# A change to a kernel

A Trainium2 kernel in raw Bass. Each change is traced through the code before it is run; then its result is given, and at the end why.

## The inputs

From the reference program:

~~~python
kernel_name = 'mk_gnn_ffn_d2_gnn_r8_9b8a14'
~~~

The reference program's inputs, by name, type and shape:

~~~text
x: float32 [1250, 512]
src: int32 [40000]
dst: int32 [40000]
L0_gnn_Ws_self: float32 [3, 512, 512]
L0_gnn_Ws_neigh: float32 [3, 512, 512]
L0_gnn_bs: float32 [3, 512]
L0_ffn_gate_w: float32 [16, 512]
L0_ffn_expert_bias: float32 [16]
L0_ffn_shared_gate_up: float32 [1024, 512]
L0_ffn_shared_down: float32 [512, 512]
L0_ffn_expert_gate_up: float32 [16, 1024, 512]
L0_ffn_expert_down: float32 [16, 512, 512]
L1_gnn_norm1_g: float32 [512]
L1_gnn_norm1_b: float32 [512]
L1_gnn_norm2_g: float32 [512]
L1_gnn_norm2_b: float32 [512]
L1_gnn_W_conv: float32 [512, 512]
L1_gnn_b_conv: float32 [512]
L1_gnn_Wq: float32 [512, 512]
L1_gnn_Wk: float32 [512, 512]
L1_gnn_Wv: float32 [512, 512]
L1_gnn_Wo: float32 [512, 512]
L1_gnn_proj: float32 [256, 64]
L1_ffn_input_patterns: float32 [256, 512]
L1_ffn_process_input_weights: float32 [1024, 256]
L1_ffn_process_values: float32 [1024, 256]
L1_ffn_output_input_weights: float32 [256, 256]
L1_ffn_output_patterns: float32 [256, 512]
~~~

## The kernel

This version passes the check below. Parts that the changes do not touch are left out, as marked.

~~~python
from contextlib import ExitStack
import concourse.bass as bass
import concourse.mybir as mybir
F32 = mybir.dt.float32
F32R = mybir.dt.float32r
BF16 = mybir.dt.bfloat16
FP16 = mybir.dt.float16
I32 = mybir.dt.int32
U32 = mybir.dt.uint32
ALU = mybir.AluOpType
ACT = mybir.ActivationFunctionType
AX = mybir.AxisListType
N_TOK, D = 1250, 512
TP = 125
NT = N_TOK // TP
KD = D // 128
# ... lines 17 to 55 left out
    def up(self):
        self.n += 1
        return 1
def build(nc, a):
    with ExitStack() as ctx:
        def sb(name, shape, dt=F32):
            return ctx.enter_context(nc.sbuf_tensor("sb_" + name, shape, dt))[:]
        def sem(name):
            return ctx.enter_context(nc.semaphore(name))
# ... lines 65 to 68 left out
        x_res = sb("x_res", [TP, NT, D])
# ... lines 70 to 73 left out
        htok, htok_r = sb_twice("htok", [TP, NT, D])
        htok_flat = htok.rearrange("p t n -> p (t n)")
        hT_conv, hT_conv_r = sb_twice("hT_conv", [128, KD * N_TOK + KD * D])
        hT = hT_conv[:, 0:KD * N_TOK].rearrange("p (k n) -> p k n", k=KD)
        w_conv = hT_conv[:, KD * N_TOK:].rearrange("p (k n) -> p k n", k=KD)
        z_reg, z_reg_r = sb_twice("z_reg", [128, NT * D])
        w_reg, w_reg_r = sb_twice("w_reg", [128, 2, 6 * 1024])
        w_conv_flat = w_conv.rearrange("p k n -> p (k n)")
        blk = sb("blk", [128, 3584])
        ident = sb("ident", [128, 128])
# ... lines 84 to 91 left out
        z_last = sb("z_last", [TP, D], F32R)
# ... lines 93 to 110 left out
        before = sb("before", [TP, TP], BF16)
# ... lines 112 to 119 left out
        psum = ctx.enter_context(nc.psum_tensor("psum", [128, 8, 512], F32))
        rows_dram = nc.dram_tensor("rows", [N_TOK, D], F32).ap()
        list_dram = nc.dram_tensor("slot_tokens", [N_SLOTS, 1], I32).ap()
        outs_dram = nc.dram_tensor("slot_outs", [N_SLOTS, D], F32).ap()
# ... lines 124 to 130 left out
        dst_f, neg_lo, key0, key, gap = (blk[0:TP, 1536 + n * ECH:1536 + (n + 1) * ECH] for n in range(5))
        sq_lo = [blk[0:TP, 3136 + n * 188:3136 + (n + 1) * 188].bitcast(BF16)[:, 0:3 * TP].rearrange(
# ... lines 133 to 146 left out
        TAIL = D - KD * TP
        self_tail = w_conv_flat[0:TP, 1928:1928 + NT * TAIL].rearrange("p (t n) -> p t n", t=NT)
        deg_row = blk[0:1, 1536:1536 + N_TOK]
        above = [v[0:TP].bitcast(BF16)[:, 0:N_TOK] for v in (w_conv_flat[:, 0:625], blk[:, 2800:3425])]
        w_flat = w_reg.rearrange("p s n -> p (s n)")
        w_gnn = w_flat.rearrange("p (m k n) -> p m k n", m=6, k=KD)
        bias_rows = blk[0:TP, 0:N_GNN * D].rearrange("p (l d) -> p l d", d=D)
        self_sum = blk[0:TP, 1536:2560].rearrange("p (l d) -> p l d", d=D)
        node_row = blk[0:TP, 2560:3584].rearrange("p (r d) -> p r d", d=D)
        normed = w_reg[0:TP, 1, 0:4 * D].rearrange("p (r n) -> p r n", r=4)
        HALF_T = NT // 2
        z_hi_rows = [z_reg_r[0:TP, i * D:(i + 1) * D] for i in range(NT)]
        z_lo_rows = [htok_r[:, i, :] for i in range(NT)]
        count_ring = [hT_conv_r[0:TP, KD * N_TOK + n * HALF_T * TP:KD * N_TOK + (n + 1) * HALF_T * TP] for n in range(3)]
        rt = blk[0:TP, 16:16 + 2400]
        zero_list = blk[:, 2600:2600 + N_SLOTS // 128].bitcast(I32)
        zero_rows = blk[:, 2660:3172]
# ... lines 164 to 197 left out
        tab_i = blk[0:1, 3230:3230 + TAB].bitcast(I32)
        shared_steps = [(o, w, f) for o, w in TOK_CHUNKS for f in range(KD)]
        xg = blk[:, 0:512]
        xgT = blk[:, 512:1024].rearrange("p (k n) -> p k n", k=KD)
        hid = blk[:, 1024:1536]
        hidT = blk[:, 1536:2048].rearrange("p (k n) -> p k n", k=KD)
        silg = blk[:, 2048:2560].rearrange("p (h n) -> p h n", h=2)
        y_blk = blk[:, 2560:3072]
        idx_all = blk[:, 3072:3072 + UNITS - PER_BLOCK + 1].bitcast(I32)
        idx = blk[:, 3228:3229].bitcast(I32)
        LAST_SLOT = 2
        a_slots = (1, 0)
        def expert_slot(slot):
            return w_reg[:, slot, :] if slot < LAST_SLOT else hT_conv[:, 0:6 * 1024]
        def expert_views(slot):
            w = expert_slot(slot)
            return (w[:, 0:W_UP].rearrange("p (k n) -> p k n", k=KD),
                    w[:, W_UP:].rearrange("p (k n) -> p k n", k=KD))
# ... lines 216 to 223 stand in the diff
        ones_w = blk[:, 3076:3201]
        half = blk[:, 3202:3204]
        s3 = blk[:, 3204:3584]
        qk = [w_reg[:, 0, 2048 + n * 1024:3072 + n * 1024].rearrange("p (f n) -> p f n", f=KD) for n in range(2)]
        qf = w_reg[:, 0, 4096:5120].rearrange("p (r t m) -> p r t m", r=2, t=2)
        kf = w_reg[:, 0, 5120:6144].rearrange("p (r t m) -> p r t m", r=2, t=2)
        qfT = w_reg[:, 1, 1040:1552].rearrange("p (m n) -> p m n", m=2)
        conv_lo_rows = [w_reg_r[0:TP, 1, 1552 + i * D:1552 + (i + 1) * D] for i in range(NT - 2)] + [
            sil_r.rearrange("p h n -> p (h n)")[0:TP, 0:D], z_last]
        conv_ring = [hT_conv_r[0:TP, n * HALF_T * TP:(n + 1) * HALF_T * TP] for n in range(4)]
        v_ext = w_reg[:, 1, 0:1040].rearrange("p (t h d) -> p t h d", t=2, h=HEADS)
        attnT = w_reg[:, 0, 4096:6096].rearrange("p (k n) -> p k n", k=KD)
        sq = [w_reg[:, 1, 2576 + n * 1024:3600 + n * 1024].rearrange("p (f n) -> p f n", f=KD) for n in range(2)]
        h_attn = w_reg[0:TP, 0, 2048:4096].rearrange("p (t d) -> p t d", d=D)
        diag = s3[:, 0:32].rearrange("p (q t h) -> p q t h", q=2, t=2)
        k_max = s3[:, 32:40]
        k_max8, k_diag = s3[0:HEADS, 40:41], s3[0:HEADS, 41:49]
        ones8 = s3[0:HEADS, 49:177]
        k_bias = s3[:, 180:196].rearrange("p (t h) -> p t h", t=2)
        q_max = s3[:, 196:212].rearrange("p (t h) -> p t h", t=2)
        q_bias = s3[:, 212:228].rearrange("p (t h) -> p t h", t=2)
        rden = s3[:, 228:244].rearrange("p (t h) -> p t h", t=2)
        bst = s3[:, 250:322].rearrange("p (k c s) -> p k c s", k=KD, c=3)
        bmv = s3[:, 322:330].rearrange("p (k s) -> p k s", k=KD)
# ... lines 248 to 256 stand in the diff
        inv_root_m = M_FEAT ** -0.5
        w_pv = w_conv_flat.rearrange("p (k n) -> p k n", n=D_PV)
        w_oi_flat = z_reg[:, 2500:3012]
        w_oi_r = w_oi_flat.rearrange("p (k n) -> p k n", k=2)
        w_pi = w_reg[:, 0, 2048:4096].rearrange("p (k n) -> p k n", k=2)
        w_ip = w_reg[:, 0, 4096:5120].rearrange("p (k n) -> p k n", k=KD)
        w_op = w_reg[:, 0, 5120:6144].rearrange("p (k n) -> p k n", k=2)
        actsT = z_reg[:, 0:2 * N_TOK].rearrange("p (k n) -> p k n", k=2)
# ... lines 265 to 274 left out
        ch = blk[0:TP, 0:400]
# ... lines 276 to 281 left out
        bad_i = blk[0:1, 400:400 + NT].bitcast(I32)
        ones_col = blk[0:TP, 420:421]
        top_s = blk[0:TP, 424:432]
        ld_edges, ld_x, ld_w0, ld_w1, ld_router = (sem("ld_" + n) for n in ("edges", "x", "w0", "w1", "router"))
        ld_shared_up, ld_shared_down = (sem("ld_shared_" + n) for n in ("up", "down"))
        ld_up = [sem(f"ld_slot{n}_up") for n in range(3)]
        ld_down = [sem(f"ld_slot{n}_down") for n in range(3)]
        ld_wconv, ld_qkv, ld_wo, ld_proj, ld_norms, ld_last, ld_values = (
            sem("ld_" + n) for n in ("wconv", "qkv", "wo", "proj", "norms", "last", "values"))
        rows_stored = [sem(f"rows_stored{n}") for n in range(4)]
        list_zeroed, outs_filled, list_scattered = (sem(n) for n in ("list_zeroed", "outs_filled", "list_scattered"))
        ld_take = [sem(f"ld_take{r}") for r in range(NT)]
        out_stored = sem("out_stored")
        v_own, g_own = (sem(n) for n in ("vector_own", "pool_own"))
        edge_pool, edge_vec, dst_turned, runs_spread = (
            sem(n) for n in ("edge_pool", "edge_vec", "dst_turned", "runs_spread"))
        IDENT, IOTAS, WIN_IOTA, TURNS, A_ZERO = 2, 4, 5, 7, 8
        CONSTS, DST_F, NEG_LO, KEY0, REACH, KEY = 5, 6, 7, 8, 11, 13
        lo_squared, lo_ready, hot_ready, adj_mm, adj_added = (
            sem(n) for n in ("lo_squared", "lo_ready", "hot_ready", "adj_mm", "adj_added"))
        adj_whole, above_seen, flag_mm, flag_ready = (
            sem(n) for n in ("adj_whole", "above_seen", "flag_mm", "flag_ready"))
        deg_mm, deg_in, deg_turned, self_in, bias_added = (
            sem(n) for n in ("deg_mm", "deg_in", "deg_turned", "self_in", "bias_added"))
        ln_moments, ln_std, ln_out = (sem(n) for n in ("ln_moments", "ln_std", "ln_out"))
        turned, hT_in = sem("turned"), sem("hT_in")
        z_mm, z_hi, z_lo = (sem(n) for n in ("z_mm", "z_hi", "z_lo"))
        counts_in, half_mm = (sem(n) for n in ("counts_in", "half_mm"))
        self_mm, neigh_mm, self_added, node_sum, x_gnn = (
            sem(n) for n in ("self_mm", "neigh_mm", "self_added", "node_sum", "x_gnn"))
        route_pool, route_pe, route_act, route_vec = (sem("route_" + n) for n in ("pool", "pe", "act", "vec"))
# ... lines 313 to 316 left out
        gate_mm, up_mm, sil_ready, hid_s_ready, down_mm, x_shared = (
            sem(n) for n in ("gate_mm", "up_mm", "sil_ready", "hid_s_ready", "down_mm", "x_shared"))
        s_pass, s_idx, s_col, s_row, s_out = (
            sem(n) for n in ("gather_may_go", "idx_in", "idx_column", "rows_in", "block_out"))
        s_xt, s_xe, s_gu, s_sil, s_hid, s_ht, s_he, s_dn, s_y = (sem(n) for n in (
            "x_turned", "x_copied", "gate_up", "silu", "hidden", "hid_turned", "hid_copied", "down", "block_y"))
        slot_free, stored, experts_over, take_added = (
            sem(n) for n in ("slot_free", "blocks_stored", "experts_over", "take_added"))
        qkv_mm, qk_in, v_in, sq_ready = (sem(n) for n in ("qkv_mm", "qk_in", "v_in", "sq_ready"))
        prep_pe, prep_vec, bn_var, bn_std, xn_ready = (
            sem(n) for n in ("prep_pe", "prep_vec", "bn_var", "bn_std", "xn_ready"))
        XN_COEF = KD + 1
        DIAG_MM, KM_MM, KMAX_TURNED, K_BIAS_MM = 1, 9, 10, 11
        MEAN_W, HALF, V_ONES, DIAG, KM_READ, K_MAX8, K_DIAG, K_BIAS = 1, 4, 5, 6, 14, 15, 17, 19
        head_pe, head_vec, head_act = (sem("head_" + n) for n in ("pe", "vec", "act"))
# ... lines 332 to 341 stand in the diff
        thr_guess, thr_refined, thr_final, counted_a, counted_b, counted_c = (
            sem(n) for n in ("thr_guess", "thr_refined", "thr_final", "counted_a", "counted_b", "counted_c"))
        neg_ready, bad_ready, bad_mm, bad_in, exp_ready = (
            sem(n) for n in ("neg_ready", "bad_ready", "bad_mm", "bad_in", "exp_ready"))
        weighed, w_inv_ready, w_turned, wT_in, agg_mm, agg_in = (
            sem(n) for n in ("weighed", "w_inv_ready", "w_turned", "wT_in", "agg_mm", "agg_in"))
# ... lines 348 to 356 stand in the diff
                ins = e.matmul(out, l, r, start=(n == 0), stop=(n == len(pairs) - 1))
            return ins
        def tile(i):
            return slice(i * TP, (i + 1) * TP)
        def vec_moments(e, n, i):
            e.bn_stats(stats[:, i, :], x_res[:, i, :]).then_inc(v_own, v.up())
            e.wait_ge(v_own, v.n)
            e.bn_aggr(mv[:, i, :], stats[:, i, :]).then_inc(ln_moments, 1)
# ... lines 365 to 371 left out
        def vec_normed(e, n, i, out):
            e.wait_ge(v_own, rstd_step[i])
            e.tensor_scalar(out, x_res[:, i, :], mv[:, i, 0:1], rstd[:, i:i + 1],
                            ALU.subtract, ALU.mult).then_inc(ln_out, 1)
        def pe_turn(e, src, b):
            for k in range(KD):
                ins = e.transpose(psum[:, b, k * TP:(k + 1) * TP], src[:, k * 128:(k + 1) * 128], ident[0:TP, 0:TP])
            ins.then_inc(turned, 1)
        def act_turned(e, i, b, func=None):
            view = psum[:, b, 0:KD * TP].rearrange("p (k n) -> p k n", k=KD)
            if func is None:
                e.copy(hT[:, :, tile(i)], view).then_inc(hT_in, 1)
            else:
                e.activation(hT[:, :, tile(i)], view, func).then_inc(hT_in, 1)
# ... lines 386 to 396 left out
        def of_tiles(t, s, first=0, last=NT):
            return [first + t - s] if 0 <= t - s < last - first else []
        v, g_ = Count(), Count()
# ... lines 400 to 439 left out
        def sync(e):
            e.dma_start(src_i, a["src"]).then_inc(ld_edges, 16)
            e.dma_start(dst_i, a["dst"]).then_inc(ld_edges, 16)
            e.dma_start(x_res[0:112], x_dram[0:112]).then_inc(ld_x, 16)
            e.dma_start(x_res[112:TP], x_dram[112:TP]).then_inc(ld_x, 16)
            e.dma_start(blk[0:TP, 0:N_GNN * D], a["L0_gnn_bs"].partition_broadcast(TP)).then_inc(ld_w0, 16)
            e.dma_start(w_flat[:, 0:2 * KD * D], a["w_gnn"][:, 0:2 * KD * D]).then_inc(ld_w0, 16)
            e.dma_start(w_flat[:, 2 * KD * D:], a["w_gnn"][:, 2 * KD * D:]).then_inc(ld_w1, 16)
            e.dma_start(gate_w.rearrange("p k n -> p (k n)"), a["L0_ffn_gate_w"]).then_inc(ld_router, 16)
            e.dma_start(bias16, a["L0_ffn_expert_bias"].partition_broadcast(TP)).then_inc(ld_router, 16)
            e.wait_ge(z_lo, 3 * NT)
            e.dma_start(w_reg[:, 0, 0:W_UP], a["w_shared"][:, 0:W_UP]).then_inc(ld_shared_up, 16)
            e.dma_start(w_reg[:, 0, W_UP:], a["w_shared"][:, W_UP:]).then_inc(ld_shared_down, 16)
            for i in range(NT):
                e.wait_ge(ln_out, NT + i + 1)
# ... lines 455 to 479 left out
            e.dma_start(w_reg[:, 1, :], a["w_qkv"]).then_inc(ld_qkv, 16)
            e.wait_ge(experts_over, 1)
            e.wait_ge(stored, 1)
            for h in range(2):
                e.dma_start(projT[h * 64:h * 64 + 64, :], a["projT"]).then_inc(ld_proj, 16)
            e.dma_start(n1[:, 0, :], a["L1_gnn_norm1_g"]).then_inc(ld_proj, 16)
            e.dma_start(n1[:, 1, :], a["L1_gnn_norm1_b"]).then_inc(ld_proj, 16)
            e.wait_ge(take_added, TOP_K * NT)
# ... lines 488 to 495 stand in the diff
            e.dma_start(w_conv_flat, a["w_values"]).then_inc(ld_values, 16)
            e.wait_ge(neigh_mm, 4 * NT)
            e.dma_start(w_oi_flat, a["w_oi"]).then_inc(ld_values, 16)
            for i in range(NT):
                e.wait_ge(x_last, i + 1)
                e.dma_start(o_dram[i], x_res[:, i, :]).then_inc(out_stored, 16)
            e.wait_ge(out_stored, 16 * NT)
# ... lines 503 to 521 left out
        def gpsimd(e):
            e.memset(ident, 0.0).then_inc(edge_pool, 1)
            e.wait_ge(edge_pool, 1)
            e.affine_select(out=ident, in_=ident, compare_op=ALU.not_equal, fill=1.0, base=0, pattern=[[-1, 128]],
# ... lines 526 to 562 left out
            e.memset(xg, 0.0).then_inc(g_own, g_.up())
            turns, end = turns_of(e)
            e.wait_ge(g_own, g_.n)
# ... lines 566 to 574 left out
                pool_rest(e, rest_a, g + whole, unit + whole * PER_BLOCK)
            with e.Fori(turns, end) as turn:
                pool_rest(e, rest_of(e, T_B, turn), block_at(e, turn), first_of(e, T_B, turn))
            total = block_at(e, end)
            e.wait_ge(s_xt, total + 1)
            e.sem_inc(s_pass, 1)
            pool_gather(e, total, DUMMY, UNIT)
            e.wait_ge(stored, 1)
# ... lines 583 to 596 stand in the diff
                   allow_small_or_imprecise_dtypes=True).then_inc(chosen_pool, 1)
            for i in range(NT):
                e.wait_ge(thr_final, i + 1)
                if i >= 2:
                    e.wait_ge(counted_c, i - 1)
                    e.wait_ge(bad_ready, i - 1)
                e.tensor_scalar(below[:, i % 2, :], acts[:, i, :], thr[:, i:i + 1], None, ALU.is_lt).then_inc(chosen_pool, 1)
                e.wait_ge(chosen_pool, BELOW + 2 * i)
                e.tensor_tensor(rest[:, i % 2, :], below[:, i % 2, :], acts[:, i, :], ALU.mult).then_inc(chosen_pool, 1)
        def act_z_hi(e, l, i, b):
            e.wait_ge(z_mm, l * NT + i + 1)
            e.copy(z_hi_rows[i], psum[0:TP, b, :]).then_inc(z_hi, 1)
        def act_counts(e, l, i):
            for h in range(2):
# ... lines 611 to 616 left out
                e.copy(counts_at(l, n), adj[:, h * HALF_T:(h + 1) * HALF_T, tile(i)]).then_inc(counts_in, 1)
        def act_self(e, i):
            e.wait_ge(self_mm, i + 1)
            e.copy(self_view(i), psum[0:TP, 5, 0:KD * TP].rearrange("p (k n) -> p k n", k=KD)).then_inc(self_in, 1)
            e.copy(self_tail[:, i, :], psum[0:TP, 5, KD * TP:D]).then_inc(self_in, 1)
# ... lines 622 to 627 left out
        def act_copy_rows(e, g):
            e.wait_ge(s_xt, g + 2)
            e.copy(xgT.rearrange("p k n -> p (k n)"), psum[:, 0, :]).then_inc(s_xe, 1)
        def act_block(e, g, unit):
# ... lines 632 to 637 left out
            e.copy(y_blk, psum[:, 5, :]).then_inc(s_y, 1)
            e.wait_ge(s_y, g + 2)
            e.dma_start(outs_dram[bass.ds(unit_of(e, unit) * UNIT, SLOTS), :], y_blk).then_inc(s_out, 16)
        def act_unit(e, g, unit):
# ... lines 642 to 646 left out
            e.copy(y_blk[:, 0:128], psum[:, 5, 0:128]).then_inc(s_y, 1)
# ... lines 648 to 653 left out
        def act_signs(e, i, t, done):
            e.activation(junk[:, 0 if t >= NT else 1, :], acts[:, i, :], ACT.Sign, bias=thr[:, i:i + 1], scale=-1.0,
# ... lines 656 to 661 left out
        def act_bad(e, i):
            e.wait_ge(bad_mm, i + 1)
            e.copy(bad_i[:, i:i + 1], psum[0:1, 0, 0:1]).then_inc(bad_in, 1)
# ... lines 665 to 669 left out
        def act_projected(e, n):
            if n < 4:
                e.wait_ge(qkv_mm, n + 1)
                e.mul(qk[n // 2][:, 2 * (n % 2):2 * (n % 2) + 2, :].rearrange("p f n -> p (f n)"),
                      psum[:, n, :], scale).then_inc(qk_in, 1)
            else:
                e.wait_ge(qkv_mm, 6)
                e.copy(v_ext[:, n - 4, :, 0:DH],
# ... lines 678 to 693 left out
        def act_head_products(e, h):
# ... lines 695 to 697 left out
            e.copy(qfT.rearrange("p m n -> p (m n)"), psum[:, 5, :]).then_inc(head_act, 1)
        def scalar(e):
            e.wait_ge(edge_vec, NEG_LO)
            e.wait_ge(edge_pool, IOTAS)
            for t in range(STEPS):
                if t < STATIC_RUNS:
                    if t >= 2:
                        e.wait_ge(lo_ready, t - 1)
                    for j in range(3):
                        c = RUN * t + j
                        e.activation(sq_lo[t % 2][:, j, :], neg_iota, ACT.Square, bias=neg_lo[:, c:c + 1],
                                     scale=-1.0).then_inc(lo_squared, 1)
                if 1 <= t <= STATIC_RUNS:
# ... lines 711 to 714 left out
                    e.activation(hot_lo[r % 2][:, 0:3, :], sq_lo[r % 2], ACT.Relu, bias=1.0,
                                 scale=-1.0).then_inc(lo_ready, 1)
# ... lines 717 to 734 left out
            for n, (o, w) in enumerate(TOK_CHUNKS):
                e.wait_ge(deg_mm, 1)
                e.copy(deg_row[:, o:o + w], psum[0:1, n, 0:w]).then_inc(deg_in, 1)
# ... lines 738 to 758 left out
            e.dma_start(outs_dram[FILL_FROM:, :].rearrange("(b p) d -> p b d", p=SLOTS),
                        zero_rows.unsqueeze(1).to_broadcast([128, (N_SLOTS - FILL_FROM) // SLOTS, D])).then_inc(outs_filled, 16)
            e.wait_ge(x_gnn, NT)
            for c, (o, w) in enumerate(TOK_CHUNKS):
                e.wait_ge(route_pe, c + 1)
                e.copy(logits_t[:, o:o + w], psum[0:N_EXP, c % 2, 0:w]).then_inc(route_act, 1)
# ... lines 765 to 803 left out
            for k in range(2, KD):
                e.activation(hT[:, k, :], hT[:, k, :], ACT.Identity, bias=bsh[:, k:k + 1],
                             scale=bsc[:, k:k + 1]).then_inc(xn_ready, 1)
# ... lines 807 to 823 left out
            for i in range(4):
                e.wait_ge(ha_mm, i + 1)
                e.copy(h_attn[:, i, :], psum[0:TP, 2 + i, :]).then_inc(ha_in, 1)
            act_counts(e, 3, NT - 1)
            for i in range(NT):
                e.wait_ge(centered, i + 1)
                if i >= LEAD:
                    e.wait_ge(sq_summed, i - LEAD + 1)
# ... lines 832 to 843 stand in the diff
                for i in of_tiles(t, 3):
                    e.wait_ge(ln_coef, i + 1)
                    e.activation(htok[:, i, :], x_res[:, i, :], ACT.Identity, bias=norm_shift[:, i:i + 1],
                                 scale=rstd[:, i:i + 1]).then_inc(ln_out, 1)
                for i in of_tiles(t, 4):
                    e.wait_ge(turned, 5 * NT + i + 1)
                    act_turned(e, i, i % 6)
            for n in range(6):
# ... lines 852 to 854 left out
            e.wait_ge(x_two, NT + 1)
# ... lines 856 to 879 left out
            for t in range(EARLY, NT + 5):
                for i in of_tiles(t, 3):
                    if i >= 2:
                        e.wait_ge(agg_mm, i - 1)
                    for g in range(2):
                        e.wait_ge(w_turned, 2 * i + g + 1)
                        e.copy(wT[:, i % 2, 4 * g:4 * g + 4, :],
                               psum[:, 1 + g, 0:4 * TP].rearrange("p (k n) -> p k n", k=4)).then_inc(wT_in, 1)
                for i in of_tiles(t, 4):
# ... lines 889 to 891 left out
                    e.copy(aggT[:, i % 2], psum[:, 4, 0:2 * TP].rearrange("p (k n) -> p k n", k=2)).then_inc(aggT_in, 1)
# ... lines 893 to 900 left out
                for i in of_tiles(t, 3):
# ... lines 902 to 905 left out
                    e.activation(agg[:, i % 2, :], psum[0:TP, 3, 0:D_PV], ACT.Copy,
                                 scale=w_inv[:, i:i + 1]).then_inc(agg_in, 1)
# ... lines 908 to 913 left out
        def vec_z(e, l, i, b, lo_rows):
            e.wait_ge(z_hi, l * NT + i + 1)
            e.tensor_tensor(lo_rows[i], psum[0:TP, b, :], z_hi_rows[i].bitcast(F32), ALU.subtract).then_inc(z_lo, 1)
# ... lines 917 to 947 left out
        def vec_turn_values(e):
# ... lines 949 to 953 left out
            e.scalar_tensor_tensor(kinds[:, 1, :], n_unit_f[0:1], 1.0, kinds[:, 0, :], ALU.is_ge,
                                   ALU.subtract).then_inc(v_own, v.up())
# ... lines 956 to 973 left out
        def vec_table(e):
# ... lines 975 to 1004 left out
            e.tensor_tensor(tab_f[:, T_BLOCK:T_BLOCK + N_TURNS], blocks_to, blocks_in, ALU.subtract).then_inc(v_own, v.up())
# ... lines 1006 to 1023 left out
        def vec_taken(e, i):
            for k in range(TOP_K):
                if k == 1 and i >= 1:
                    vec_rstd(e, 2, i - 1)
                    vec_normed(e, 2, i - 1, htok[:, i - 1, :])
# ... lines 1029 to 1032 left out
                e.scalar_tensor_tensor(x_res[:, i, :], ring[:, r, :], gating[:, i, k:k + 1], x_res[:, i, :],
                                       ALU.mult, ALU.add).then_inc(take_added, 1)
        def vec_token_stats(e, c):
            first, last = STAT_TILES[c]
            e.wait_ge(hT_in, 4 * NT + last)
            for k in range(KD):
                e.bn_stats(bst[:, k, c, :], hT[:, k, first * TP:last * TP]).then_inc(v_own, v.up())
        def vec_head_features(e, h):
# ... lines 1041 to 1047 left out
            e.scalar_tensor_tensor(q_bias[:, :, h], diag[:, 0, :, h], -1.0, q_max[:, :, h], ALU.mult,
                                   ALU.subtract).then_inc(head_vec, 1)
# ... lines 1050 to 1066 left out
        def vec_convolved(e, i):
            e.wait_ge(neigh_mm, 3 * NT + i + 1)
            total = psum[0:TP, 6 + i % 2, :]
            e.scalar_tensor_tensor(total, total, inv_deg[:, i:i + 1], b_conv, ALU.mult,
                                   ALU.add).then_inc(v_own, v.up())
            e.wait_ge(v_own, v.n)
            e.scalar_tensor_tensor(htok[:, i, :], total, 0.0, htok[:, i, :], ALU.max, ALU.add).then_inc(conv_added, 1)
# ... lines 1074 to 1134 left out
        def vec_keys(e):
            e.tensor_scalar(base, first_dst, float(N_TOK - WIN), None, ALU.min).then_inc(v_own, v.up())
            e.tensor_tensor(by_run(gap), by_run(dst_f), first_dst.unsqueeze(2).to_broadcast([TP, RUNS, RUN]),
                            ALU.subtract).then_inc(v_own, v.up())
            e.wait_ge(v_own, v.n)
            e.tensor_tensor(by_run(key), by_run(key0), base.unsqueeze(2).to_broadcast([TP, RUNS, RUN]),
                            ALU.subtract).then_inc(v_own, v.up())
# ... lines 1142 to 1144 left out
        def vector(e):
# ... lines 1146 to 1158 left out
            e.scalar_tensor_tensor(neg_lo, tile_i, float(TP), src_i, ALU.mult, ALU.subtract).then_inc(edge_vec, 1)
# ... lines 1160 to 1166 left out
            for q in range(2):
                e.tensor_scalar(reach_spread[:, q * RUNS:(q + 1) * RUNS], ident[0:RUNS, 0:RUNS], reach[:, q:q + 1],
# ... lines 1169 to 1172 left out
            e.tensor_tensor(run_span, psum[0:TP, 1, RUNS:2 * RUNS], first_dst, ALU.subtract).then_inc(v_own, v.up())
# ... lines 1174 to 1185 left out
            for t in range(STATIC_RUNS + 2):
# ... lines 1187 to 1210 left out
                for i in every(t, FIRST_LN + 3, 2):
                    if i >= 3:
                        e.wait_ge(turned, i - 2)
                    vec_normed(e, 0, i, htok[:, 7 + i % 3, :])
# ... lines 1215 to 1217 left out
            with e.Fori(0, turns) as turn:
                first = e.value_load(turn_i[0:1, bass.ds(turn_of(e, turn), 1)], min_val=0, max_val=STATIC_RUNS)
                with e.Fori(first, RUNS) as run:
# ... lines 1221 to 1227 left out
                    e.tensor_scalar(win_key[:, 0, :], dst_f[:, cols], win_at[:, 0:1], None, ALU.subtract)
                    e.drain()
                    e.tensor_copy(base_i[:, RUNS:], win_at[0:1, 1:2])
                    e.tensor_scalar(win_key[:, 1, :], key0[:, cols], win_at[:, 1:2], None, ALU.subtract)
# ... lines 1232 to 1270 left out
            for l in range(N_GNN):
# ... lines 1272 to 1280 left out
                else:
                    for t in range(NT + 3):
# ... lines 1283 to 1292 left out
                        for i in of_tiles(t, 0):
                            vec_node_sum(e, l, i)
                            e.wait_ge(node_sum, l * NT + i + 1)
                            e.tensor_tensor(x_res[:, i, :], x_res[:, i, :], node_row[:, i % 2, :], ALU.add).then_inc(x_gnn, 1)
# ... lines 1297 to 1355 left out
            e.tensor_tensor(base_f, base_f, n_unit_f, ALU.subtract).then_inc(v_own, v.up())
# ... lines 1357 to 1383 left out
            for i in range(NT):
                e.wait_ge(down_mm, i + 1)
                e.tensor_tensor(x_res[:, i, :], x_res[:, i, :], psum[0:TP, 2 + i % 6, :], ALU.add).then_inc(x_shared, 1)
# ... lines 1387 to 1399 left out
            for i in range(NT):
# ... lines 1401 to 1403 left out
                if i == DENSE_TILES:
                    e.wait_ge(stored, 1)
                    e.wait_ge(experts_over, 1)
                    e.memset(ones_w, 1.0).then_inc(prep_vec, 1)
# ... lines 1408 to 1414 left out
            vec_normed(e, 2, NT - 1, htok[:, NT - 1, :])
# ... lines 1416 to 1432 left out
            e.tensor_tensor(bsh, n1[:, 1, :], bsh, ALU.subtract).then_inc(bn_var, 1)
# ... lines 1434 to 1445 left out
            e.tensor_scalar(k_diag, ident[0:HEADS, 0:HEADS], k_max8, None, ALU.mult).then_inc(prep_vec, 1)
# ... lines 1447 to 1449 left out
            for s in range(2):
                e.scalar_tensor_tensor(k_bias[:, s, :], diag[:, 1, s, :], -1.0, psum[:, 5, 0:HEADS], ALU.mult,
                                       ALU.subtract).then_inc(prep_vec, 1)
            vec_z(e, 3, 3, 7, conv_lo_rows)
            e.wait_ge(ld_norms, 3 * 16)
# ... lines 1455 to 1464 left out
            for s in range(2):
                e.wait_ge(at_turned, s + 1)
                e.tensor_copy(attnT[:, :, s * 128:(s + 1) * 128],
                              psum[:, s, :].rearrange("p (k n) -> p k n", k=KD)).then_inc(attnT_in, 1)
            e.wait_ge(attnT_in, 2)
            e.tensor_copy(attnT[:, :, N_DENSE:4 * TP],
                          attnT[:, :, N_DENSE - 1:N_DENSE].to_broadcast([128, KD, 4 * TP - N_DENSE])).then_inc(attnT_in, 1)
            vec_convolved(e, SUMS_IN_TURNS)
            for i in range(LEAD):
                e.wait_ge(conv_added, i + 1)
                e.wait_ge(ha_in, min(i, DENSE_TILES) + 1)
                e.tensor_tensor(htok[:, i, :], htok[:, i, :], h_attn[:, min(i, DENSE_TILES), :],
                                ALU.add).then_inc(y_ready, 1)
            vec_convolved(e, SUMS_IN_TURNS + 1)
            e.wait_ge(bn2_pe, LEAD_MEAN)
            off, rest_h = psum[0:TP, 0, :], h_attn[:, DENSE_TILES, :]
            e.wait_ge(y_ready, LEAD)
            e.scalar_tensor_tensor(rest_h, off, -1.0 / (LEAD * TP), rest_h, ALU.mult, ALU.add).then_inc(v_own, v.up())
            for i in range(NT):
                if i > SUMS_IN_TURNS + 1:
                    vec_convolved(e, i)
                if i < LEAD:
                    e.scalar_tensor_tensor(htok[:, i, :], off, -1.0 / (LEAD * TP), htok[:, i, :], ALU.mult,
                                           ALU.add).then_inc(centered, 1)
                else:
                    e.wait_ge(conv_added, i + 1)
                    e.wait_ge(v_own, v.n)
                    e.tensor_tensor(htok[:, i, :], htok[:, i, :], rest_h, ALU.add).then_inc(centered, 1)
            e.wait_ge(bn2_pe, SUMS_A)
            e.tensor_scalar(sums_a, psum[:, 1, 0:2 * KD], 1.0 / N_TOK, None, ALU.mult).then_inc(v_own, v.up())
            e.wait_ge(v_own, v.n)
            e.wait_ge(bn2_pe, SUMS_B)
# ... lines 1497 to 1518 stand in the diff
                    e.wait_ge(v_own, rstd_step[i])
                    e.scalar_tensor_tensor(norm_shift[:, i:i + 1], mv[:, i, 0:1], -1.0, rstd[:, i:i + 1], ALU.mult,
                                           ALU.mult).then_inc(ln_coef, 1)
                for i in of_tiles(t, 1):
                    e.wait_ge(x_two, i + 1)
                    vec_moments(e, 3, i)
                for i in of_tiles(t, 0):
                    if i % 2 == 0:
                        e.tensor_tensor(htok[:, i, :], htok[:, i, :], sc2, ALU.mult).then_inc(v_own, v.up())
# ... lines 1528 to 1535 stand in the diff
                    e.wait_ge(counted_b, i + 1)
                    vec_refine(e, i, thr_final)
                for i in of_tiles(t, 2):
                    e.wait_ge(counted_a, i + 1)
                    vec_refine(e, i, thr_refined)
                for i in of_tiles(t, 1):
                    vec_guess(e, i)
# ... lines 1543 to 1549 left out
            for t in range(EARLY, NT + 5):
                for i in of_tiles(t, 5):
                    e.wait_ge(pat_mm, i + 1)
                    e.tensor_tensor(x_res[:, i, :], x_res[:, i, :], psum[0:TP, 6 + i % 2, :], ALU.add).then_inc(x_last, 1)
# ... lines 1554 to 1561 left out
        def pe_first_product(e, n):
# ... lines 1563 to 1567 left out
            if n % 8 == 0:
                e.wait_ge(hT_in, i + 1)
# ... lines 1570 to 1609 left out
        def pe_turn_rows(e, g):
            e.wait_ge(s_row, g * 16 + 16)
            for k in range(KD):
                ins = e.transpose(psum[:, 0, k * 128:(k + 1) * 128], xg[:, k * 128:(k + 1) * 128], ident)
            ins.then_inc(s_xt, 1)
        def pe_turn_hidden(e, g, h):
# ... lines 1616 to 1618 left out
            for k in range(2):
                ins = e.transpose(psum[:, 3 + h, k * 128:(k + 1) * 128],
                                  hid[:, h * HF + k * 128:h * HF + (k + 1) * 128], ident)
# ... lines 1622 to 1645 left out
        def pe_unit(e, slot, landing, g):
# ... lines 1647 to 1660 left out
            e.transpose(psum[:, 3, 0:128], hid[:, 0:128], ident).then_inc(s_ht, 2)
# ... lines 1662 to 1672 left out
        def pe_slot_free(e):
            e.matmul(psum[0:1, 6, 0:2], ident[:, 0:1], ident[:, 0:2], start=True, stop=True).then_inc(slot_free, 1)
        def pe_turn_normed(e, i):
            e.wait_ge(ln_out, 2 * NT + i + 1)
            if i >= 2:
                e.wait_ge(hT_in, 4 * NT + i - 1)
            pe_turn(e, htok[:, i, :], 6 + i % 2)
        def pe_conv_z(e, i):
            e.wait_ge(xn_ready, KD)
            if i >= 2:
                e.wait_ge(z_lo, 3 * NT + i - 1)
            pe_z(e, 3, i, w_conv, 6 + i % 2)
        def pe_conv_sum(e, flag, i):
            e.wait_ge(z_lo, 4 * NT)
# ... lines 1687 to 1694 stand in the diff
                ins = e.matmul(psum[:, b, s * 256:(s + 1) * 256], qk[n][rows, h // 2, s * 128:(s + 1) * 128],
                               projT[rows, :], start=True, stop=True)
            return ins
        def pe_head_features(e, h):
            if h >= 2:
                e.wait_ge(head_act, PER_HEAD_ACT * (h - 2) + QF_EXP)
            pe_features(e, 1, h, 2 * (h % 2)).then_inc(head_pe, 1)
            pe_features(e, 0, h, 2 * (h % 2) + 1).then_inc(head_pe, 1)
        def pe_head_products(e, h):
# ... lines 1704 to 1713 left out
            for m in range(2):
                for s in range(2):
                    ins = e.transpose(psum[:, 5, m * 256 + s * 128:m * 256 + (s + 1) * 128],
                                      qf[:, r, s, m * 128:(m + 1) * 128], ident)
# ... lines 1718 to 1725 left out
        def tensor(e):
            e.wait_ge(edge_pool, IDENT)
            e.wait_ge(edge_vec, DST_F)
            for j in range(RUN):
                ins = e.transpose(psum[0:RUNS, 0, j * TP:(j + 1) * TP], by_run(dst_f)[:, :, j], ident[0:TP, 0:TP])
# ... lines 1731 to 1733 left out
            for t in range(STATIC_RUNS):
                for i in every(t, FIRST_LN + 4, 2):
                    e.wait_ge(ln_out, i + 1)
                    if i >= 2:
                        e.wait_ge(hT_in, i - 1)
                    pe_turn(e, htok[:, 7 + i % 3, :], 6 + i % 2)
# ... lines 1740 to 1779 left out
            for l in range(N_GNN):
                if l > 0:
                    for i in range(NT):
                        n = l * NT + i
                        e.wait_ge(hT_in, n + 1)
# ... lines 1785 to 1787 left out
                for t in range(NT + after):
                    for i in of_tiles(t, after):
                        n = (l + 1) * NT + i
                        if l == N_GNN - 1:
                            e.wait_ge(ln_out, NT + i + 1)
                        else:
                            e.wait_ge(node_sum, l * NT + i + 1)
                        e.wait_ge(hT_in, n)
                        pe_turn(e, normed[:, i % 4, :] if l == N_GNN - 1 else node_row[:, i % 2, :], 7)
# ... lines 1797 to 1815 left out
            e.wait_ge(hT_in, 4 * NT)
# ... lines 1817 to 1823 left out
            for i in range(NT):
                ins = e.transpose(psum[0:TP, 1, i * N_EXP:(i + 1) * N_EXP], logits_t[:, tile(i)],
                                  ident[0:N_EXP, 0:N_EXP])
# ... lines 1827 to 1870 left out
            e.matmul(psum[0:1, 6, 0:2], ident[:, 0:1], ident[:, 0:2], start=True, stop=True).then_inc(experts_over, 1)
            for i in range(DENSE_TILES):
                pe_turn_normed(e, i)
            e.wait_ge(hT_in, 4 * NT + DENSE_TILES)
# ... lines 1875 to 1909 left out
            e.transpose(psum[0:HEADS, 4, 0:128], k_max, ident).then_inc(prep_pe, 1)
# ... lines 1911 to 1915 left out
            e.wait_ge(hT_in, 5 * NT)
# ... lines 1917 to 1927 left out
            for s in range(2):
                for k in range(KD):
                    ins = e.transpose(psum[:, s, k * 128:(k + 1) * 128], attn[:, s, k * 128:(k + 1) * 128], ident)
                ins.then_inc(at_turned, 1)
            pe_conv_sum(e, flag, SUMS_IN_TURNS)
            e.wait_ge(attnT_in, 3)
            e.wait_ge(ld_wo, 16)
            for i in range(4):
                group(e, psum[0:TP, 2 + i, :], [(attnT[:, k, tile(i)], w_o[:, k, :]) for k in range(KD)]).then_inc(ha_mm, 1)
            pe_conv_sum(e, flag, SUMS_IN_TURNS + 1)
            for i in range(LEAD):
                e.wait_ge(y_ready, i + 1)
                ins = e.matmul(psum[0:TP, 0, :], ones_w[0:TP, :], htok[:, i, :], start=(i == 0), stop=(i == LEAD - 1))
            ins.then_inc(bn2_pe, 1)
            for i in range(SUMS_IN_TURNS + 2, NT):
                pe_conv_sum(e, flag, i)
            e.wait_ge(centered, NT - 1)
            for k in range(KD):
                group(e, psum[:, 1, k:k + 1], [(htok[:, i, k * 128:(k + 1) * 128], ones_w[0:TP, 0:1])
                                               for i in range(LEAD, NT - 1)])
            e.wait_ge(sq_summed, LEAD - 1)
            e.wait_ge(bn2_act, SQUARED - 1)
            for k in range(KD):
# ... lines 1951 to 1958 stand in the diff
                group(e, psum[:, 3, k:k + 1], [(htok[:, NT - 1, k * 128:(k + 1) * 128],
                                                                  ones_w[0:TP, 0:1])])
            e.wait_ge(bn2_act, SQUARED)
            for k in range(KD):
# ... lines 1963 to 1984 stand in the diff
                (o, w), f = TOK_CHUNKS[n // 2], n % 2
                group(e, psum[:, n, 0:w], [(w_ip[:, k, f * 128:(f + 1) * 128], hT[:, k, o:o + w])
                                           for k in range(KD)]).then_inc(ia_mm, 1)
            e.wait_ge(ia_in, 6)
            for i in range(NT):
                for h in range(2):
                    n = 2 * i + h
                    if n >= 4:
# ... lines 1993 to 1997 left out
            for t in range(EARLY, NT + 5):
                for i in of_tiles(t, 3):
                    e.wait_ge(w_inv_ready, i + 1)
                    for g in range(2):
                        if i >= 1:
                            e.wait_ge(wT_in, 2 * (i - 1) + g + 1)
                        for k in range(4):
                            c = (4 * g + k) * 128
                            ins = e.transpose(psum[:, 1 + g, k * TP:(k + 1) * TP], wexp[i % 3][:, c:c + 128],
                                              ident[0:TP, 0:TP])
                        ins.then_inc(w_turned, 1)
                for i in of_tiles(t, 4):
                    e.wait_ge(agg_in, i + 1)
                    e.wait_ge(aggT_in, i)
                    for k in range(2):
                        ins = e.transpose(psum[:, 4, k * TP:(k + 1) * TP], agg[:, i % 2, k * 128:(k + 1) * 128],
                                          ident[0:TP, 0:TP])
# ... lines 2015 to 2047 left out
def host_arrays(inputs):
# ... lines 2049 to 2057 left out
    out["w_expert"] = np.stack([np.concatenate([by_blocks(gu.T), by_blocks(dn.T)], axis=1).reshape(128, -1, 512).swapaxes(0, 1)
                                for gu, dn in zip(g["L0_ffn_expert_gate_up"], g["L0_ffn_expert_down"])])
    out["L0_ffn_gate_w"] = by_blocks(g["L0_ffn_gate_w"].T)
    out["L0_ffn_expert_bias"] = g["L0_ffn_expert_bias"]
    out["w_qkv"] = np.concatenate([by_blocks(g[n]) for n in ("L1_gnn_Wq", "L1_gnn_Wk", "L1_gnn_Wv")], axis=1)
    out["w_last"] = np.concatenate([by_blocks(w) for w in (
        g["L1_gnn_Wo"], g["L1_ffn_process_input_weights"].T, g["L1_ffn_input_patterns"].T,
        g["L1_ffn_output_patterns"])], axis=1)
# ... lines 2066 to 2074 stand in the diff
    import numpy as np
    import concourse.bacc as bacc
    from concourse.bass_utils import run_bass_kernel_spmd
    nc = bacc.Bacc("TRN2", target_bir_lowering=False, num_devices=1)
    arrays = host_arrays(inputs)
    aps = {n: nc.dram_tensor(n, list(v.shape), mybir.dt.from_np(v.dtype), kind="ExternalInput").ap()
           for n, v in arrays.items()}
    aps["out"] = nc.dram_tensor("out", [N_TOK, D], F32, kind="ExternalOutput").ap()
# ... lines 2083 to 2085 left out
~~~

## The check

Each version is built for the chip and then run in the instruction-level simulator with its race detector on. The run must end, and the outputs must be finite and agree with the reference within bounds. A version can fail by a data race, a semaphore race, a deadlock, NaN or inf, wrong values, a read of memory that it has not written, or a refusal by the build. The simulator fills memory that was never written with NaN and refuses most reads of bytes that still belong to an earlier tile. The race detector takes semaphore waits and drains, with what follows from them, as order. Queue order serves between TensorE's matmuls and transposes, except in the row-tile case below; on another engine it does not order a compute instruction's write after an earlier compute instruction's read, whatever the distance. It also counts as data races, when nothing orders them, two engines on one PSUM bank and 32-partition quadrant, reads included; two matmuls from different row tiles of one tiling mode into one bank and quadrant; and two Pool instructions in which different Q7 cores both read or both write the same 16 partitions, the cores being counted from each operand's start partition. A wait on an engine's compute instruction covers its earlier compute instructions. Most reads of SBUF or PSUM bytes last written under another tensor's name are refused, padding included.

## Change 1, to the kernel above

~~~diff
--- before.py
+++ after.py
@@ -216,8 +216,8 @@
         ring = z_reg[0:TP, :].rearrange("p (r n) -> p r n", n=D)
         w_q, w_k, w_v = (w_reg[:, 1, n * 2048:(n + 1) * 2048].rearrange("p (k n) -> p k n", k=KD) for n in range(3))
         w_o = w_reg[:, 0, 0:2048].rearrange("p (k n) -> p k n", k=KD)
-        b_conv = blk[0:TP, 0:D]
-        diag_s, diag_c = (blk[:, (1 + n) * D:(2 + n) * D] for n in range(2))
+        b_conv, beta2 = (blk[0:TP, n * D:(n + 1) * D] for n in range(2))
+        diag_mean, diag_s = w_reg[:, 1, 2064:2064 + D], blk[:, 2 * D:3 * D]
         attn = blk[:, 1536:2560].rearrange("p (t d) -> p t d", d=D)
         projT = blk[:, 2560:2816]
         kv = blk[:, 2816:3076].rearrange("p (r m d) -> p r m d", r=2, m=2)
@@ -248,9 +248,10 @@
         bsc, bsh = s3[:, 330:334], s3[:, 334:338]
         squares = [w_reg[0:TP, 1, n * D:(n + 1) * D] for n in range(3)] + [
             blk[0:TP, 1536 + n * D:1536 + (n + 1) * D] for n in range(3)]
-        n2 = s3[:, 340:348].rearrange("p (m k) -> p m k", m=2)
+        gamma2 = s3[:, 340:344]
         sums_a, sums2 = s3[:, 348:356], s3[:, 356:364]
-        factor2, shift2, std2 = s3[:, 364:368], s3[:, 32:36], s3[:, 36:40]
+        factor2, std2 = s3[:, 364:368], s3[:, 36:40]
+        mean2 = w_reg[0:TP, 1, 2576:2576 + D]
         norm_shift = s3[0:TP, 0:NT]
         sc2 = w_reg[0:TP, 1, 1552:1552 + D]
         scale = DH ** -0.25
@@ -332,10 +333,10 @@
         K_MM, Q_MM, KV_MM, QF_TURNED, ATT_MM, PER_HEAD_PE = 1, 2, 3, 4, 5, 5
         KF, Q_BIAS, QF, KV_IN, ATT, PER_HEAD_VEC = 1, 2, 3, 4, 6, 6
         KF_EXP, QF_EXP, QFT_IN, PER_HEAD_ACT = 2, 4, 5, 5
-        at_turned, attnT_in, ha_mm, ha_in, sq_summed = (
-            sem(n) for n in ("at_turned", "attnT_in", "ha_mm", "ha_in", "sq_summed"))
-        conv_added, y_ready, centered, x_mm, ln_coef, scaled_pool, x_two = (
-            sem(n) for n in ("conv_added", "y_ready", "centered", "x_mm", "ln_coef", "scaled_pool", "x_two"))
+        at_turned, attnT_in, ha_mm, ha_in, shifted = (
+            sem(n) for n in ("at_turned", "attnT_in", "ha_mm", "ha_in", "shifted"))
+        conv_added, y_ready, centered, sq_summed, ln_coef, scaled_pool, x_two = (
+            sem(n) for n in ("conv_added", "y_ready", "centered", "sq_summed", "ln_coef", "scaled_pool", "x_two"))
         bn2_pe, bn2_act, bn2_vec = (sem(n) for n in ("bn2_pe", "bn2_act", "bn2_vec"))
         ia_mm, ia_in, chosen_pool, proc_mm, acts_in = (
             sem(n) for n in ("ia_mm", "ia_in", "chosen_pool", "proc_mm", "acts_in"))
@@ -348,9 +349,9 @@
         agg_turned, aggT_in, o_mm, outT_in, pat_mm, x_last = (
             sem(n) for n in ("agg_turned", "aggT_in", "o_mm", "outT_in", "pat_mm", "x_last"))
         BELOW = 2
-        LEAD_MEAN, SUMS_A, SUMS_B, FACTOR_ROW = 1, 2, 3, 4
-        SQUARED, STD, DIAG_C, ROW_IN = NT, NT + 1, NT + 1 + KD, NT + 2 + KD
-        VAR, DIAG_S, SHIFT = 1, 1 + KD, 2 + KD
+        LEAD_MEAN, SUMS_A, SUMS_B, MEAN_ROW, FACTOR_ROW = 1, 2, 3, 4, 5
+        SQUARED, STD, MEAN_IN, FACTOR_IN = NT, NT + 1, NT + 2, NT + 3
+        DIAG_MEAN, VAR, DIAG_S = KD, KD + 1, 2 * KD + 1
         LEAD = 6
         def group(e, out, pairs):
             for n, (l, r) in enumerate(pairs):
@@ -488,8 +489,8 @@
             e.dma_start(w_conv_flat, a["L1_gnn_W_conv"]).then_inc(ld_wconv, 16)
             e.dma_start(w_reg[:, 0, 0:KD * D], a["w_last"][:, 0:KD * D]).then_inc(ld_wo, 16)
             e.dma_start(b_conv, a["L1_gnn_b_conv"].partition_broadcast(TP)).then_inc(ld_norms, 16)
-            e.dma_start(n2[:, 0, :], a["L1_gnn_norm2_g"]).then_inc(ld_norms, 16)
-            e.dma_start(n2[:, 1, :], a["L1_gnn_norm2_b"]).then_inc(ld_norms, 16)
+            e.dma_start(beta2, a["L1_gnn_norm2_b"].partition_broadcast(TP)).then_inc(ld_norms, 16)
+            e.dma_start(gamma2, a["L1_gnn_norm2_g"]).then_inc(ld_norms, 16)
             e.wait_ge(centered, NT)
             e.dma_start(w_reg[:, 0, KD * D:], a["w_last"][:, KD * D:]).then_inc(ld_last, 16)
             e.wait_ge(z_mm, 4 * NT)
@@ -583,14 +584,21 @@
             e.wait_ge(down_mm, NT)
             for i in range(NT):
                 pool_take(e, i)
+            e.wait_ge(ld_norms, 3 * 16)
+            for i in range(NT):
+                e.wait_ge(ln_out, 2 * NT + i + 1)
+                e.tensor_tensor(x_res[:, i, :], x_res[:, i, :], beta2, ALU.add).then_inc(shifted, 1)
             for i in range(1, LEAD):
                 e.wait_ge(bn2_act, i + 1)
                 if i >= 2:
                     e.wait_ge(sq_summed, i - 1)
                 e.tensor_tensor(squares[0], squares[0], squares[i], ALU.add).then_inc(sq_summed, 1)
-            e.wait_ge(bn2_act, ROW_IN)
+            e.wait_ge(bn2_act, MEAN_IN)
             for i in range(1, NT, 2):
                 e.wait_ge(centered, i + 1)
+                e.tensor_tensor(htok[:, i, :], htok[:, i, :], mean2, ALU.subtract).then_inc(g_own, g_.up())
+                e.wait_ge(g_own, g_.n)
+                e.wait_ge(bn2_act, FACTOR_IN)
                 e.tensor_tensor(htok[:, i, :], htok[:, i, :], sc2, ALU.mult).then_inc(scaled_pool, 1)
             e.wait_ge(x_two, NT)
             e.iota(iota16, [[1, 16]], base=0, channel_multiplier=0,
@@ -832,12 +840,10 @@
                 e.square(squares[i if i < LEAD else i - LEAD + 1], htok[:, i, :]).then_inc(bn2_act, 1)
             e.wait_ge(bn2_vec, VAR)
             e.activation(std2, sums2[:, KD:], ACT.Sqrt, bias=eps).then_inc(bn2_act, 1)
-            e.wait_ge(bn2_vec, SHIFT)
-            for k in range(KD):
-                e.activation(diag_c[:, k * 128:(k + 1) * 128], ident, ACT.Copy,
-                             scale=shift2[:, k:k + 1]).then_inc(bn2_act, 1)
+            e.wait_ge(bn2_pe, MEAN_ROW)
+            e.copy(mean2, psum[0:TP, 2, :]).then_inc(bn2_act, 1)
             e.wait_ge(bn2_pe, FACTOR_ROW)
-            e.copy(sc2, psum[0:TP, 2, :]).then_inc(bn2_act, 1)
+            e.copy(sc2, psum[0:TP, 4, :]).then_inc(bn2_act, 1)
             for t in range(NT + 5):
                 for i in of_tiles(t, 2):
                     act_std(e, 3, i)
@@ -1497,22 +1503,25 @@
             e.scalar_tensor_tensor(sums2, psum[:, 3, 0:2 * KD], 1.0 / N_TOK, sums_a, ALU.mult,
                                    ALU.add).then_inc(v_own, v.up())
             e.wait_ge(v_own, v.n)
+            for k in range(KD):
+                e.tensor_scalar(diag_mean[:, k * 128:(k + 1) * 128], ident, sums2[:, k:k + 1], None,
+                                ALU.mult).then_inc(bn2_vec, 1)
             e.tensor_tensor(sums_a[:, 0:KD], sums2[:, 0:KD], sums2[:, 0:KD], ALU.mult).then_inc(v_own, v.up())
             e.wait_ge(v_own, v.n)
             e.tensor_tensor(sums2[:, KD:], sums2[:, KD:], sums_a[:, 0:KD], ALU.subtract).then_inc(bn2_vec, 1)
             e.wait_ge(bn2_act, STD)
             e.reciprocal(std2, std2).then_inc(v_own, v.up())
             e.wait_ge(v_own, v.n)
-            e.wait_ge(ld_norms, 3 * 16)
-            e.tensor_tensor(factor2, std2, n2[:, 0, :], ALU.mult).then_inc(v_own, v.up())
+            e.tensor_tensor(factor2, std2, gamma2, ALU.mult).then_inc(v_own, v.up())
             e.wait_ge(v_own, v.n)
             for k in range(KD):
                 e.tensor_scalar(diag_s[:, k * 128:(k + 1) * 128], ident, factor2[:, k:k + 1], None,
                                 ALU.mult).then_inc(bn2_vec, 1)
-            e.tensor_tensor(shift2, sums2[:, 0:KD], factor2, ALU.mult).then_inc(v_own, v.up())
-            e.wait_ge(v_own, v.n)
-            e.tensor_tensor(shift2, n2[:, 1, :], shift2, ALU.subtract).then_inc(bn2_vec, 1)
-            e.wait_ge(bn2_act, ROW_IN)
+            e.wait_ge(bn2_act, MEAN_IN)
+            for i in range(0, NT, 2):
+                e.tensor_tensor(htok[:, i, :], htok[:, i, :], mean2, ALU.subtract).then_inc(v_own, v.up())
+            e.wait_ge(v_own, v.n)
+            e.wait_ge(bn2_act, FACTOR_IN)
             for t in range(NT + 3):
                 for i in of_tiles(t, 2):
                     vec_rstd(e, 3, i)
@@ -1528,8 +1537,8 @@
                         e.wait_ge(v_own, v.n)
                     else:
                         e.wait_ge(scaled_pool, i // 2 + 1)
-                    e.wait_ge(x_mm, i + 1)
-                    e.tensor_tensor(x_res[:, i, :], htok[:, i, :], psum[0:TP, 6 + i % 2, :], ALU.add).then_inc(x_two, 1)
+                    e.wait_ge(shifted, i + 1)
+                    e.tensor_tensor(x_res[:, i, :], x_res[:, i, :], htok[:, i, :], ALU.add).then_inc(x_two, 1)
             e.memset(ones_col, 1.0).then_inc(x_two, 1)
             for t in range(NT + 3):
                 for i in of_tiles(t, 3):
@@ -1687,8 +1696,6 @@
             if i >= 2:
                 e.wait_ge(conv_added, i - 1)
             pe_neighbours(e, flag, 3, i, 6 + i % 2, conv_lo_rows)
-        def pe_residual(e, i):
-            e.matmul(psum[0:TP, 6 + i % 2, :], ident[0:TP, 0:TP], x_res[:, i, :], start=True, stop=False)
         def pe_features(e, n, h, b):
             rows = slice(64 * (h % 2), 64 * (h % 2) + 64)
             for s in range(2):
@@ -1951,8 +1958,6 @@
                 ins = group(e, psum[:, 1, KD + k:KD + k + 1], [(squares[n][:, k * 128:(k + 1) * 128], ones_w[0:TP, 0:1])
                                                                for n in range(NT - LEAD)])
             ins.then_inc(bn2_pe, 1)
-            e.wait_ge(conv_added, NT - 1)
-            pe_residual(e, 0)
             e.wait_ge(centered, NT)
             e.wait_ge(ha_in, 4)
             for k in range(KD):
@@ -1963,22 +1968,15 @@
                 ins = group(e, psum[:, 3, KD + k:KD + k + 1], [(squares[NT - LEAD][:, k * 128:(k + 1) * 128],
                                                                         ones_w[0:TP, 0:1])])
             ins.then_inc(bn2_pe, 1)
-            e.wait_ge(conv_added, NT)
-            pe_residual(e, 1)
+            e.wait_ge(bn2_vec, DIAG_MEAN)
+            e.matmul(psum[0:TP, 2, :], ones_w, diag_mean, start=True, stop=True).then_inc(bn2_pe, 1)
             e.wait_ge(bn2_vec, DIAG_S)
-            e.matmul(psum[0:TP, 2, :], ones_w, diag_s, start=True, stop=True).then_inc(bn2_pe, 1)
-            e.wait_ge(bn2_act, DIAG_C)
-            for t in range(NT + 3):
-                for i in of_tiles(t, 0):
-                    if i >= 2:
-                        e.wait_ge(x_two, i - 1)
-                        pe_residual(e, i)
-                    e.matmul(psum[0:TP, 6 + i % 2, :], ones_w, diag_c, start=False, stop=True).then_inc(x_mm, 1)
-                for i in of_tiles(t, 3):
-                    e.wait_ge(ln_out, 3 * NT + i + 1)
-                    if i >= 6:
-                        e.wait_ge(hT_in, 5 * NT + i - 5)
-                    pe_turn(e, htok[:, i, :], i % 6)
+            e.matmul(psum[0:TP, 4, :], ones_w, diag_s, start=True, stop=True).then_inc(bn2_pe, 1)
+            for i in range(NT):
+                e.wait_ge(ln_out, 3 * NT + i + 1)
+                if i >= 6:
+                    e.wait_ge(hT_in, 5 * NT + i - 5)
+                pe_turn(e, htok[:, i, :], i % 6)
             e.wait_ge(hT_in, 6 * NT)
             e.wait_ge(ld_last, 16)
             for n in range(6):
@@ -2066,9 +2064,10 @@
     out["w_values"] = by_blocks(g["L1_ffn_process_values"])
     out["w_oi"] = by_blocks(g["L1_ffn_output_input_weights"].T)
     out["projT"] = np.ascontiguousarray(g["L1_gnn_proj"].T)
-    for n in ("L1_gnn_norm1_g", "L1_gnn_norm1_b", "L1_gnn_norm2_g", "L1_gnn_norm2_b"):
+    for n in ("L1_gnn_norm1_g", "L1_gnn_norm1_b", "L1_gnn_norm2_g"):
         out[n] = np.ascontiguousarray(g[n].reshape(KD, 128).T)
-    out["L1_gnn_b_conv"] = g["L1_gnn_b_conv"]
+    for n in ("L1_gnn_b_conv", "L1_gnn_norm2_b"):
+        out[n] = g[n]
     out["L1_gnn_W_conv"] = by_blocks(g["L1_gnn_W_conv"])
     return out
 def kernel(**inputs):
~~~

### Trace

1. Hunks in order.
- Views: `beta2` = `blk[0:TP, 512:1024]`; `diag_mean` = `w_reg[:,1,2064:2576]`; `diag_s` = `blk[:,1024:1536]`; `diag_c` dropped.
- `gamma2` = `s3[:,340:344]`; `mean2` = `w_reg[0:TP,1,2576:3088]`; `shift2` dropped.
- Semaphores: `x_mm` dropped, `shifted` added. Constants: MEAN_ROW 4, FACTOR_ROW 5, MEAN_IN 12, FACTOR_IN 13, DIAG_MEAN 4, VAR 5, DIAG_S 9.
- sync: `beta2` and `gamma2` loaded on `ld_norms`.
- gpsimd: new loop `x_res += beta2`; odd tiles subtract `mean2` before the `sc2` product.
- scalar: copies bank 2 to `mean2`, bank 4 to `sc2`.
- vector: writes `diag_mean`, uses `gamma2`, subtracts `mean2` on even tiles; final add `x_res += htok` waits on `shifted`.
- tensor: `pe_residual` and its `conv_added` waits removed; two matmuls into banks 2 and 4; plain turn loop.
- host: `norm2_b` passed flat.

2. Counts. `bn2_vec`: four `diag_mean` writes give 4, the variance 5, four `diag_s` writes 9. `bn2_pe`: lead mean 1, sums 2 and 3, bank 2 gives 4, bank 4 gives 5. `bn2_act`: ten squares 10, sqrt 11, `mean2` 12, `sc2` 13. `ld_norms`: three DMAs, 48. Each semaphore keeps one incrementing engine and all constants agree.

3. Arithmetic. Before: `x + h*s + (beta - mean*s)`. After: `(x + beta) + (h - mean)*s`. `ones_w.T @ diag_mean` spreads `sums2[:,k]` over the rows as `diag_s` does the factor. `diag_mean` reads `sums2[:,0:KD]`; the later vector write touches `sums2[:, KD:]` only. The forms are equal up to rounding.

4. Does `x_res += beta2` on Pool collide with readers of `x_res`? Tile i waits `ln_out >= 2*NT+i+1`: 21 for i=0, 26 for i=5, 30 for i=9. That increment comes from `vec_normed(e, 2, i, ...)`, which reads `x_res[:, i]`; the wait covers earlier vector work (`take_added` writes, `bn_stats`). The next vector access waits `shifted >= i+1`. Between the two, the printed lines work on `htok` and `hT`. Successive Pool instructions use different tiles, all starting at partition 0, so the cores match. This access is ordered.

5. Is the `beta2` load safe? It writes `blk[0:125, 512:1024]`, formerly `xgT`. Sync has waited `experts_over >= 1` and `stored >= 1`. `xgT` is written by scalar and read by the expert matmuls, which precede the `experts_over` matmul in TensorE order. The readers of `beta2` wait `ld_norms >= 48`. No later view of `blk` covers those bytes: `ch`, `bad_i`, `ones_col` and `top_s` end at column 432. The source is flat [512] with `partition_broadcast`, same form as `b_conv`, shape [125, 512]. `gamma2` lost its own wait, but vector already ran `e.wait_ge(ld_norms, 3 * 16)` after `vec_z(e, 3, 3, 7, ...)`. Both close.

6. Can the new Pool loop deadlock? It needs `ld_norms` (after `take_added >= TOP_K*NT`, fed by the `pool_take` loop just above) and `ln_out` 30 from vector, neither dependent on later Pool work. PE waits DIAG_MEAN then DIAG_S; vector reaches DIAG_S after STD; scalar issues sqrt after VAR, before waiting MEAN_ROW. Pool waits MEAN_IN after its `sq_summed` increments. No cycle appears.

7. PSUM bank 2. The last reader is `e.copy(h_attn[:, 0], psum[0:TP, 2, :])`; PE has `e.wait_ge(ha_in, 4)` before the matmul. Scalar reads after MEAN_ROW. Bank 4 was read for `h_attn[:, 2]`, covered by the same wait; the copy follows FACTOR_ROW. Later `pe_turn` into banks 2 and 4 waits `ln_out >= 31+i`, which follows `ln_coef`, which follows vector's `bn2_act >= FACTOR_IN`. The matmul into bank 4 can overlap the scalar read of bank 2: different banks.

8. Removed waits. `conv_added >= NT-1` and `>= NT` guarded banks 6/7 for `pe_residual` only. `centered >= NT` stays and follows `conv_added >= 10`. `x_two >= i-1` guarded banks 6/7, unused in the new loop; their later use follows `hT_in >= 6*NT`. Turn loop: i=0 bank 0, i=6 bank 0 after `hT_in >= 51`, i=9 bank 3 after 54; unchanged.

9. Subtraction on `htok`. Readers before it: scalar squares (covered by `bn2_act >= 12`) and PE column sums (before `bn2_pe` 3, which vector waited; Pool gets it through scalar's wait on MEAN_ROW). Vector's own `centered` writes: PE waited `centered >= NT` before SUMS_B, which vector waited. Subtract then multiply is separated by `v_own` and `g_own` waits. Ordered.

10. Who last wrote the bytes of `diag_mean` and `mean2`? Slot 1 columns: `conv_lo_rows[i]` = `w_reg_r[0:TP, 1, 1552+512i : ...]` for i=0..7, so row 0 is 1552:2064, row 1 is 2064:2576, row 2 is 2576:3088. `diag_mean` is row 1, `mean2` row 2, `sc2` row 0. Readers of these rows are the neighbour matmuls; the last precedes `neigh_mm` 40, which `vec_convolved(e, 9)` waited, and scalar waited `bn2_pe >= 4`, later in TensorE order. `sq[0]` (2576:3600) belongs to the earlier preparation phase. Both new views are written whole under the `w_reg` name before the first read: `diag_mean` on 128 partitions in four blocks, `mean2` on 125. `squares[0..2]` end at 1536, no overlap.

11. Is `diag_s` at its new place free? It covers `blk[:,1024:1536]`, the old `diag_c` and former `hid`; `squares[3]` starts at 1536. Vector writes it fully; expert-phase users ended before `experts_over` and `stored`, both waited by vector at `i == DENSE_TILES`.

12. Operand legality. `diag_mean` is a plain fp32 matmul operand in `w_reg`, like `squares[0..2]` and `w_o`; moving size 128 x 512, output one bank. The alias `w_reg_r` holds float32r matmul operands at the same bytes, and `diag_mean` is written there as fp32 after those matmuls; `sc2` is likewise an fp32 write over row 0, though never a matmul operand. The body of `sb_twice` is left out, and the Trainium skill does not say whether the builder relates the two names. Pool operands are all SBUF. Vector's final add has two SBUF inputs from partition 0.

13. Last uses. `mean2` and `diag_mean` are read before `x_two` 10; the later views of `w_reg` in the printed lines, `w_pi`, `w_ip` and `w_op`, lie in slot 0. Vector neighbours: `sums_a[:,0:KD]` write after the earlier read is covered by the preceding `v_own` wait. `norm_shift` in `s3[0:10]` is untouched by the new names.

14. Weighing. Counts agree, no wait cycle was found and the arithmetic is equivalent. The riskiest new access is Pool's in-place write to `x_res[:, i]`, closed by `e.wait_ge(ln_out, 2 * NT + i + 1)` before and `e.wait_ge(shifted, i + 1)` after; next is `diag_mean` over `conv_lo_rows[1]`, closed by the `neigh_mm` wait in `vec_convolved`. The version is expected to pass.

Verdict before the run: it passes the check (chance of passing: 77 in 100).

### Result

The version passed the check. It also gave the right result on a Trainium2 chip.

## Why change 1 passed

A near version failed with a data race:

~~~text
PsumBankConflict: PSUM bank conflict (core 0): Activation READ(psum) and the earlier DVE READ(psum) both use PSUM bank 2, partitions 0-31, and nothing orders them: the earlier instruction is DVE instruction #1237 and engine Activation is only synchronized with DVE instructions through #1226.
Prior Instruction I-6258 : DVE TensorTensor out=[dt.float32@sb_htok_set+4096:[[5120, 125], [1, 512]]] in=[dt.float32@sb_htok_set+4096:[[5120, 125], [1, 512]], dt.float32@psum_set+1024:[[4096, 125], [1, 512]]] op=AluOpType.subtract  update:S[vector_own]++1
[cut]
~~~

From that version to this one:

~~~diff
--- before.py
+++ after.py
@@ -1518,7 +1518,7 @@
                 e.tensor_scalar(diag_s[:, k * 128:(k + 1) * 128], ident, factor2[:, k:k + 1], None,
                                 ALU.mult).then_inc(bn2_vec, 1)
-            e.wait_ge(bn2_pe, MEAN_ROW)
+            e.wait_ge(bn2_act, MEAN_IN)
             for i in range(0, NT, 2):
-                e.tensor_tensor(htok[:, i, :], htok[:, i, :], psum[0:TP, 2, :], ALU.subtract).then_inc(v_own, v.up())
+                e.tensor_tensor(htok[:, i, :], htok[:, i, :], mean2, ALU.subtract).then_inc(v_own, v.up())
             e.wait_ge(v_own, v.n)
             e.wait_ge(bn2_act, FACTOR_IN)
~~~

The easiest place to break was the new mean row in PSUM bank 2, which VectorE (even tiles) and Pool (odd tiles) both need. Here only ScalarE reads it, once: `e.copy(mean2, psum[0:TP, 2, :])` after `e.wait_ge(bn2_pe, MEAN_ROW)`. Vector then runs `e.wait_ge(bn2_act, MEAN_IN)` and subtracts the SBUF copy `mean2`.

The near version had Vector wait `bn2_pe >= MEAN_ROW` and subtract `psum[0:TP, 2, :]` directly. ScalarE's copy, needed because GpSimd cannot reach PSUM, is released by the same count, so both engines read bank 2 unordered. The message names the Vector side: I-6258, a subtract with output `sb_htok_set+4096`, tile 8 (8 × 512), and input `psum_set+1024`, bank 2 (2 × 512). The Activation side is cut, but the counts fit the `mean2` copy: eleven Vector instructions (five subtracts, four `diag_s` writes, `factor2` and the reciprocal) lead from #1226 to #1237, so #1226 is the variance write, and ScalarE's `bn2_vec >= VAR` wait precedes that copy. Activation was synchronized only through DVE #1226, while the read is #1237.

The rule comes from the check and from the Trainium skill, "PSUM — Partial Sum Buffer": two engines on one bank and 32-partition quadrant collide, reads against reads included, and the chip raises an error and returns wrong data. Message and page agree. The near version on a chip: not run. With `mean2`, Vector no longer touches bank 2 there; this version was also right on a chip.

The trace in hindsight. Steps 7 and 9 decided it: step 7 ordered banks 2 and 4 with Scalar as the only new reader, step 9 put the subtractions behind `bn2_act >= 12`. Neither stated that Vector reading `mean2` rather than bank 2 avoids the conflict; step 14 named Pool's `x_res` write as riskiest instead. Steps 4, 5, 6, 8, 10 and 11 leaned partly on left-out lines (earlier `ln_out` counts, expert-phase users of `blk`, `pool_take`, users of banks 6/7, `pe_neighbours`). Step 12's doubt about `sb_twice` is settled: the build accepted `diag_mean` as a matmul operand, the simulator refused no read, and the chip result was right.

To carry over. When a change adds a PSUM row that several engines consume, check that no two engines read the same bank and quadrant with nothing ordering the reads: reads collide too, so one engine waits for the other's read, or, as here, one engine copies it to SBUF and the others wait on that copy.
